# Input layer-norm statistics moved one slot earlier in the pipeline, with the ScalarE work inside a slot reordered

A Trainium2 kernel in raw Bass, reviewed for correctness before it was run.

## The reference

~~~python
import numpy as np
import jax
import jax.numpy as jnp
def _softmax(x, axis=-1):
    return jax.nn.softmax(x, axis=axis)
def _gelu(x):
    return jax.nn.gelu(x, approximate=True)
def _silu(x):
    return jax.nn.silu(x)
def _sigmoid(x):
    return jax.nn.sigmoid(x)
def _layernorm(x, axis=-1, eps=1e-05):
    m = jnp.mean(x, axis=axis, keepdims=True)
    v = jnp.var(x, axis=axis, keepdims=True)
    return (x - m) / jnp.sqrt(v + eps)
def _scatter_add(tgt, idx, src, axis=0):
    return tgt.at[idx].add(src)
def _segment_sum(src, seg, n):
    return jax.ops.segment_sum(src, seg, n)
kernel_name = 'mk_adj_preln_d1_adj_r2_758b52'
def setup_inputs(seed: int=0):
    np.random.seed(seed)
    _w = jnp.asarray
    def _rec_inputs():
        import jax
        import jax.numpy as jnp
        _gk = jax.random.key(seed)
        x = -0.0002928 + 1 * jax.random.normal(jax.random.fold_in(_gk, 1), (64, 128, 256), jnp.float32)
        _a = jax.random.bernoulli(jax.random.fold_in(_gk, 2), 0.125, (64, 128, 128))
        _a = jnp.logical_or(_a, jnp.swapaxes(_a, -1, -2))
        _a = jnp.logical_or(_a, jnp.eye(128, dtype=bool))
        adj = _a.astype(jnp.int32)
        return (x, adj)
    x, adj = _rec_inputs()
    def _L0_gnn_setup():
        import jax, jax.numpy as jnp
        import numpy as np
        L = 3
        D = 256
        B, N = (8, 512)
        EPS = 1e-05
        def layernorm(x, gamma, beta):
            mu = jnp.mean(x, axis=-1, keepdims=True)
            var = jnp.var(x, axis=-1, keepdims=True)
            return (x - mu) * jax.lax.rsqrt(var + EPS) * gamma + beta
        key = jax.random.key(seed)
        ks = jax.random.split(key, 12)
        s = 1.0 / np.sqrt(D)
        node_features = jax.random.normal(ks[0], (B, N, D), dtype=jnp.float32)
        adjacency_matrix = jax.random.randint(ks[1], (B, N, N), 0, 2, dtype=jnp.int32)
        return {'node_features': node_features, 'adjacency_matrix': adjacency_matrix, 'attn_w': jax.random.normal(ks[2], (L, 2 * D), dtype=jnp.float32) * (1.0 / np.sqrt(2 * D)), 'attn_b': jax.random.normal(ks[3], (L,), dtype=jnp.float32) * 0.01, 'W1': jax.random.normal(ks[4], (L, D, 4 * D), dtype=jnp.float32) * s, 'b1': jnp.zeros((L, 4 * D), dtype=jnp.float32), 'W2': jax.random.normal(ks[5], (L, 4 * D, D), dtype=jnp.float32) * (1.0 / np.sqrt(4 * D)), 'b2': jnp.zeros((L, D), dtype=jnp.float32), 'g1': jnp.ones((L, D), dtype=jnp.float32), 'beta1': jnp.zeros((L, D), dtype=jnp.float32), 'g2': jnp.ones((L, D), dtype=jnp.float32), 'beta2': jnp.zeros((L, D), dtype=jnp.float32)}
    _L0_gnn_all = _L0_gnn_setup()
    _L0_gnn_in = {k: v for k, v in _L0_gnn_all.items() if k in ('attn_w', 'attn_b', 'W1', 'b1', 'W2', 'b2', 'g1', 'beta1', 'g2', 'beta2')}
    del _L0_gnn_all
    return {'x': x, 'adj': adj, 'L0_gnn_attn_w': _L0_gnn_in['attn_w'], 'L0_gnn_attn_b': _L0_gnn_in['attn_b'], 'L0_gnn_W1': _L0_gnn_in['W1'], 'L0_gnn_b1': _L0_gnn_in['b1'], 'L0_gnn_W2': _L0_gnn_in['W2'], 'L0_gnn_b2': _L0_gnn_in['b2'], 'L0_gnn_g1': _L0_gnn_in['g1'], 'L0_gnn_beta1': _L0_gnn_in['beta1'], 'L0_gnn_g2': _L0_gnn_in['g2'], 'L0_gnn_beta2': _L0_gnn_in['beta2']}
def reference(x, adj, L0_gnn_attn_w, L0_gnn_attn_b, L0_gnn_W1, L0_gnn_b1, L0_gnn_W2, L0_gnn_b2, L0_gnn_g1, L0_gnn_beta1, L0_gnn_g2, L0_gnn_beta2):
    import jax
    import jax.numpy as jnp
    def _L0_gnn_ref(node_features, adjacency_matrix, attn_w, attn_b, W1, b1, W2, b2, g1, beta1, g2, beta2):
        import jax, jax.numpy as jnp
        import numpy as np
        L = 3
        D = 256
        B, N = (8, 512)
        EPS = 1e-05
        def layernorm(x, gamma, beta):
            mu = jnp.mean(x, axis=-1, keepdims=True)
            var = jnp.var(x, axis=-1, keepdims=True)
            return (x - mu) * jax.lax.rsqrt(var + EPS) * gamma + beta
        n = adjacency_matrix.shape[-1]
        mask = adjacency_matrix.astype(jnp.float32) + jnp.eye(n, dtype=jnp.float32) > 0
        x = node_features
        d = x.shape[-1]
        for l in range(attn_w.shape[0]):
            si = x @ attn_w[l, :d]
            sj = x @ attn_w[l, d:]
            scores = si[:, :, None] + sj[:, None, :] + attn_b[l]
            scores = jnp.where(scores >= 0, scores, 0.2 * scores)
            scores = jnp.where(mask, scores, -jnp.inf)
            attn = jax.nn.softmax(scores, axis=-1)
            agg = jnp.einsum('bij,bjd->bid', attn, x)
            h = layernorm(x + agg, g1[l], beta1[l])
            ff = jax.nn.gelu(h @ W1[l] + b1[l], approximate=False) @ W2[l] + b2[l]
            x = layernorm(h + ff, g2[l], beta2[l])
        return x
    h = jnp.maximum(_layernorm(x, axis=-1), 0.0)
    x = x + _L0_gnn_ref(h, adj, L0_gnn_attn_w, L0_gnn_attn_b, L0_gnn_W1, L0_gnn_b1, L0_gnn_W2, L0_gnn_b2, L0_gnn_g1, L0_gnn_beta1, L0_gnn_g2, L0_gnn_beta2)
    return x
_drawn_inputs = setup_inputs
def setup_inputs(seed=0):
    import zlib
    import numpy as np
    out = dict(_drawn_inputs(seed))
    spreads = {'L0_gnn_b1': (0.0, 0.1),
     'L0_gnn_b2': (0.0, 0.1),
     'L0_gnn_g1': (1.0, 0.2),
     'L0_gnn_beta1': (0.0, 0.1),
     'L0_gnn_g2': (1.0, 0.2),
     'L0_gnn_beta2': (0.0, 0.1)}
    factors = {'L0_gnn_attn_b': 174.29}
    for name, (base, spread) in spreads.items():
        noise = np.random.default_rng([zlib.crc32(name.encode()), seed]).standard_normal(out[name].shape)
        drawn = base * np.exp(spread * noise) if base else spread * noise
        out[name] = jnp.asarray(drawn.astype(out[name].dtype))
    for name, factor in factors.items():
        out[name] = (out[name] * factor).astype(out[name].dtype)
    return out
~~~

## The kernel before

This version passed the check below.

~~~python
from collections import namedtuple
from contextlib import ExitStack
import concourse.bass as bass
from concourse import mybir
F32 = mybir.dt.float32
F32R = mybir.dt.float32r
I32 = mybir.dt.int32
ALU = mybir.AluOpType
ACT = mybir.ActivationFunctionType
AX_X = mybir.AxisListType.X
P = 128
GG = 4
TOK = GG * P
EPS = 1e-5
SLOPE = 0.2
BIG = 1e30
LOOP_FROM, LOOP_TO = 10, 43
HRING = 6
GRING = 4
HBANKS = 3
Item = namedtuple("Item", "l g q before")
def build(nc, x, adj, attn_w, attn_b, W1, b1, W2, b2, g1, beta1, g2, beta2, out):
    G, N, D = x.shape
    L, _, H = W1.shape
    assert N == P and D == 2 * P and G % GG == 0
    NG = G // GG
    KD = D // P
    C = H // P
    LAST = 3 * (NG - 1) + 4 * (L - 1)
    def exists(s):
        return s >= 0 and 0 <= s // L - s % L < NG
    def ordinal(s):
        return sum(exists(t) for t in range(s))
    def item(s):
        if not exists(s):
            return None
        return Item(s % L, s // L - s % L, ordinal(s), ordinal(s - 4) if s % L else None)
    def loop_item(s, k):
        first, second = item(s), item(s + L)
        assert second.g == first.g + 1 and second.q == first.q + L
        linear = s % L and second.before == first.before + L
        before = k * L + first.before if linear else None
        return Item(s % L, k + first.g, k * L + first.q, before)
    def for_all_slots(eng, slot, first):
        for s in range(first, LOOP_FROM):
            slot(s, lambda d: item(s + d))
        with eng.Fori(0, (LOOP_TO - LOOP_FROM) // L) as k:
            for s in range(LOOP_FROM, LOOP_FROM + L):
                slot(s, lambda d: loop_item(s + d, k))
        for s in range(LOOP_TO, LAST + 2):
            slot(s, lambda d: item(s + d))
    def wait(eng, sem, n):
        if not isinstance(n, int) or n > 0:
            eng.wait_ge(sem, n)
    with ExitStack() as ctx:
        def sb(name, shape, dt=F32):
            return ctx.enter_context(nc.sbuf_tensor(name, shape, dt))
        def sem(name):
            return ctx.enter_context(nc.semaphore(name))
        w1hi = sb("w1hi", [P, L, KD, H], F32R)
        w1lo = sb("w1lo", [P, L, KD, H], F32R)
        w2hi = sb("w2hi", [P, L, C, D], F32R)
        w2lo = sb("w2lo", [P, L, C, D], F32R)
        hid_hi = sb("hid_hi", [P, HRING, TOK], F32R)
        hid_lo = sb("hid_lo", [P, HRING, TOK], F32R)
        gel = sb("gel", [P, GRING, TOK])
        ht32 = sb("ht32", [P, L, KD, TOK])
        ht_hi = sb("ht_hi", [P, KD, TOK], F32R)
        ht_lo = sb("ht_lo", [P, KD, TOK], F32R)
        xs = sb("xs", [P, L, GG, D])
        y2t = sb("y2t", [P, KD, TOK])
        stage = sb("stage", [P, 2, H])
        xres = stage[:, 0, :].rearrange("p (g d) -> p g d", g=GG)
        xout = stage[:, 1, :].rearrange("p (g d) -> p g d", g=GG)
        xraw = sb("xraw", [P, GG, D])
        adji = sb("adji", [P, L, GG, P], I32)
        scores = sb("scores", [P, 2, GG * P])
        pen = scores[:, 0].rearrange("p (g j) -> p g j", g=GG)
        sc = scores[:, 1].rearrange("p (g j) -> p g j", g=GG)
        junk = scores[:].rearrange("p a b -> p (a b)").bitcast(mybir.dt.bfloat16).rearrange(
            "p (n d) -> p n d", d=D)
        E = sb("E", [P, GG, P])
        ET = sb("ET", [P, GG, P])
        ident = sb("ident", [P, P])
        diag = sb("diag", [P, P])
        fence = sb("fence", [P, 1])
        attn_rows = sb("attn_rows", [P, L, 2, D])
        ln2_rows = sb("ln2_rows", [P, 2, L, D])
        attn_bias = sb("attn_bias", [P, L])
        NV = L * (C + 3 * KD)
        vec_rows = sb("vec_rows", [NV, P])
        vec = sb("vec", [P, NV])
        dots = sb("dots", [P, 2, GG])
        si = sb("si", [P, GG])
        mx = sb("mx", [P, GG])
        zm = sb("zm", [P, GG])
        mrow = sb("mrow", [P, GG])
        negm = sb("negm", [P, GG])
        den = sb("den", [P, GG])
        rden = sb("rden", [P, GG])
        halfs = sb("halfs", [P, GG])
        st = {n: sb(f"st{n}", [P, GG, 6]) for n in "012"}
        mv = {n: sb(f"mv{n}", [P, GG, 2]) for n in "012"}
        ve = {n: sb(f"ve{n}", [P, GG]) for n in "012"}
        rstd = {n: sb(f"rstd{n}", [P, GG]) for n in "012"}
        nmr = {n: sb(f"nmr{n}", [P, GG]) for n in "02"}
        def b1c(l, c): return vec[:, l * C + c:l * C + c + 1]
        def dcol(n, l, m):
            at = L * C + (n * L + l) * KD + m
            return vec[:, at:at + 1]
        def b2c(l, m): return dcol(0, l, m)
        def g1c(l, m): return dcol(1, l, m)
        def beta1c(l, m): return dcol(2, l, m)
        hbank = [ctx.enter_context(nc.psum_tensor(f"hbank{i}", [P, TOK], F32)) for i in range(HBANKS)]
        acc = [ctx.enter_context(nc.psum_tensor(f"acc{i}", [P, TOK], F32)) for i in range(KD)]
        turn = [ctx.enter_context(nc.psum_tensor(f"turn{i}", [P, TOK], F32)) for i in range(2)]
        sbank = ctx.enter_context(nc.psum_tensor("sbank", [P, TOK], F32))
        const_in = sem("const_in")
        const_set = sem("const_set")
        vec_turned = sem("vec_turned")
        vec_ready = sem("vec_ready")
        w_in = [sem(f"w_in{i}") for i in range(2)]
        w_hi = sem("w_hi")
        w_lo = sem("w_lo")
        adj_in = [sem(f"adj_in{l}") for l in range(L)]
        xraw_in = sem("xraw_in")
        xres_in = sem("xres_in")
        out_in_dram = sem("out_in_dram")
        ffn1_n = sem("ffn1_n")
        ffn2_n = sem("ffn2_n")
        agg_n = sem("agg_n")
        ytok_n = sem("ytok_n")
        sjb_n = sem("sjb_n")
        et_n = sem("et_n")
        zt_n = sem("zt_n")
        y2t_n = sem("y2t_n")
        pen_n = sem("pen_n")
        dots_n = sem("dots_n")
        si_n = sem("si_n")
        mask_n = sem("mask_n")
        mx_n = sem("mx_n")
        zm_n = sem("zm_n")
        mrow_n = sem("mrow_n")
        negm_n = sem("negm_n")
        z_n = sem("z_n")
        score_n = sem("score_n")
        rden_n = sem("rden_n")
        y1_n = sem("y1_n")
        z1_n = sem("z1_n")
        htlo_n = sem("htlo_n")
        st_n = {n: sem(f"st{n}_n") for n in "012"}
        mv_n = {n: sem(f"mv{n}_n") for n in "012"}
        ve_n = {n: sem(f"ve{n}_n") for n in "012"}
        nmr_n = {n: sem(f"nmr{n}_n") for n in "02"}
        lo_n = sem("lo_n")
        gelu_n = sem("gelu_n")
        hi_n = sem("hi_n")
        z2_n = sem("z2_n")
        ht32_n = sem("ht32_n")
        hthi_n = sem("hthi_n")
        exp_n = sem("exp_n")
        et_sb = sem("et_sb")
        x0_n = sem("x0_n")
        rstd_n = {n: sem(f"rstd{n}_n") for n in "012"}
        gam_n = sem("gam_n")
        x_n = sem("x_n")
        out_ready = sem("out_ready")
        block = ctx.enter_context(nc.Block())
        def group(t, g):
            return t.rearrange("(n g) p d -> n p g d", g=GG)[g]
        halves = [(l, w, h) for l in range(L) for w in range(2) for h in range(2)]
        def half_in_dram(l, w, h):
            if w == 0:
                return W1[l, h * P:(h + 1) * P, :]
            return W2[l].rearrange("(h c p) d -> h p c d", h=2, p=P)[h]
        def half_on_chip(parts, l, w, h):
            t = parts[w]
            return t[:, l, h, :] if w == 0 else t[:, l, h * (C // 2):(h + 1) * (C // 2), :]
        def half_staged(n, w):
            t = stage[:, n % 2, :]
            return t if w == 0 else t.rearrange("p (c d) -> p c d", d=D)
        @block.sync
        def _(sp):
            rows = 0
            for t, pieces in ((b1, C), (b2, KD), (g1, KD), (beta1, KD)):
                n = L * pieces
                sp.dma_start(vec_rows[rows:rows + n, :], t.rearrange("l (c p) -> (l c) p", p=P)).then_inc(const_in, 16)
                rows += n
            sp.dma_start(attn_rows[:], attn_w.rearrange("l (t d) -> l t d", t=2).partition_broadcast(P)).then_inc(const_in, 16)
            sp.dma_start(ln2_rows[:, 0], g2.partition_broadcast(P)).then_inc(const_in, 16)
            sp.dma_start(ln2_rows[:, 1], beta2.partition_broadcast(P)).then_inc(const_in, 16)
            sp.dma_start(attn_bias[:], attn_b.partition_broadcast(P)).then_inc(const_in, 16)
            def load_xraw(i, done):
                wait(sp, x0_n, done)
                sp.dma_start(xraw[:], group(x, i.g)).then_inc(xraw_in, 16)
            def load_adj(i, done):
                wait(sp, pen_n, done)
                sp.dma_start(adji[:, i.l], group(adj, i.g)).then_inc(adj_in[i.l], 16)
            def load_weights(n):
                l, w, h = halves[n]
                wait(sp, w_lo, n - 1)
                sp.dma_start(half_staged(n, w), half_in_dram(l, w, h)).then_inc(w_in[n % 2], 16)
            load_xraw(item(0), 0)
            for s in (0, 4, 8):
                if exists(s):
                    load_adj(item(s), 0)
            for n in range(4):
                load_weights(n)
            load_xraw(item(3), GG)
            def slot(s, at):
                if s % L == 1 and at(5):
                    load_xraw(at(5), GG * at(5).g)
                if s % L == 1 and at(1):
                    wait(sp, out_ready, at(1).g)
                    sp.dma_start(xres, group(x, at(1).g)).then_inc(xres_in, 16)
                if at(4) and at(1):
                    load_adj(at(4), at(1).q + 1 if at(1) else 0)
                if s in (1, 2):
                    for n in range(4 * s, 4 * s + 4):
                        load_weights(n)
                if s == 6:
                    sp.wait_ge(w_lo, len(halves))
                if s % L == 0 and at(-1):
                    wait(sp, out_ready, at(-1).g + 1)
                    sp.dma_start(group(out, at(-1).g), xout).then_inc(out_in_dram, 16)
            for_all_slots(sp, slot, -1)
            sp.wait_ge(out_in_dram, 16 * NG)
        @block.gpsimd
        def _(pool):
            pool.memset(ident[:], 0.0).then_inc(const_set, 1)
            pool.memset(diag[:], -BIG).then_inc(const_set, 1)
            pool.memset(halfs[:], -0.5).then_inc(const_set, 1)
            pool.wait_ge(const_set, 3)
            for t, fill in ((ident, 1.0), (diag, BIG)):
                pool.affine_select(out=t[:], in_=t[:], compare_op=ALU.not_equal, fill=fill, base=0,
                                   pattern=[[-1, P]], channel_multiplier=1).then_inc(const_set, 1)
            pool.wait_ge(const_set, 5)
            pool.wait_ge(const_in, 16 * 8)
            def make_rstd(n, q):
                pool.wait_ge(ve_n[n], q + 1)
                pool.tensor_tensor(rstd[n][:], ve[n][:], halfs[:], ALU.pow).then_inc(rstd_n[n], 1)
            def next_x(i):
                t = xs[:, i.l + 1] if i.l < L - 1 else xout
                pool.wait_ge(z2_n, GG * (i.q + 1))
                pool.tensor_tensor(t, t, ln2_rows[:, 0, i.l].unsqueeze(1).to_broadcast([P, GG, D]),
                                   ALU.mult).then_inc(gam_n, 1)
                pool.wait_ge(gam_n, i.q + 1)
                pool.tensor_tensor(t, t, ln2_rows[:, 1, i.l].unsqueeze(1).to_broadcast([P, GG, D]),
                                   ALU.add).then_inc(x_n, 1)
                if i.l == L - 1:
                    pool.wait_ge(x_n, i.q + 1)
                    pool.wait_ge(xres_in, 16 * (i.g + 1))
                    pool.tensor_tensor(t, t, xres, ALU.add).then_inc(out_ready, 1)
            def slot(s, at):
                if at(1):
                    wait(pool, z1_n, GG * at(1).q)
                    make_rstd("1", at(1).q)
                if at(-1):
                    wait(pool, z2_n, GG * at(-1).q)
                    make_rstd("2", at(-1).q)
                    next_x(at(-1))
                if s % L == 0 and at(3):
                    wait(pool, x0_n, GG * at(3).g)
                    make_rstd("0", at(3).g)
            for_all_slots(pool, slot, -3)
        @block.vector
        def _(dve):
            dve.wait_ge(const_in, 16 * 8)
            dve.wait_ge(vec_turned, 1)
            dve.tensor_copy(vec[:], sbank[:, 0:NV]).then_inc(vec_ready, 1)
            dve.wait_ge(vec_ready, 1)
            def split_weights(l):
                for n in range(4 * l, 4 * l + 4):
                    dve.wait_ge(w_hi, n + 1)
                    dve.tensor_tensor(half_on_chip((w1lo, w2lo), *halves[n]), half_staged(n, halves[n][1]),
                                      half_on_chip((w1hi, w2hi), *halves[n]).bitcast(F32),
                                      ALU.subtract).then_inc(w_lo, 1)
            def stats(n, q, src, ready=None, per=1):
                for g in range(GG):
                    if ready and g % per == 0:
                        dve.wait_ge(ready, (GG // per) * q + g // per + 1)
                    dve.bn_stats(st[n][:, g], src(g)).then_inc(st_n[n], 1)
                dve.wait_ge(st_n[n], GG * (q + 1))
                dve.memset(fence[:], 0.0)
                for g in range(GG):
                    dve.bn_aggr(mv[n][:, g], st[n][:, g]).then_inc(mv_n[n], 1)
                dve.wait_ge(mv_n[n], GG * (q + 1))
                dve.tensor_scalar(ve[n][:], mv[n][:, :, 1], EPS, None, ALU.add).then_inc(ve_n[n], 1)
            def minus_mean(n, q):
                dve.wait_ge(rstd_n[n], q + 1)
                dve.scalar_tensor_tensor(out=nmr[n][:], in0=mv[n][:, :, 0], scalar=-1.0, in1=rstd[n][:],
                                         op0=ALU.mult, op1=ALU.mult).then_inc(nmr_n[n], 1)
            def split(i, c):
                hi, lo, g32 = hid_hi[:, c % HRING], hid_lo[:, c % HRING], gel[:, c % GRING]
                if c >= HRING:
                    dve.wait_ge(ffn2_n, C * i.q + c - HRING + 1)
                dve.wait_ge(hi_n, C * i.q + c + 1)
                dve.tensor_tensor(lo, g32, hi.bitcast(F32), ALU.subtract).then_inc(lo_n, 1)
            def residual(i):
                wait(dve, ytok_n, 2 * i.q)
                dve.wait_ge(ffn2_n, C * (i.q + 1))
                for m in range(KD):
                    dve.scalar_tensor_tensor(out=y2t[:, m], in0=acc[m][:], scalar=b2c(i.l, m),
                                             in1=ht32[:, i.l, m], op0=ALU.add, op1=ALU.add).then_inc(y2t_n, 1)
            def node_dots(i):
                if i.l == 0:
                    dve.wait_ge(x0_n, GG * (i.g + 1))
                else:
                    dve.wait_ge(x_n, i.before + 1)
                wait(dve, sjb_n, i.q)
                wait(dve, exp_n, GG * i.q)
                for t in (1, 0):
                    for g in range(GG):
                        last = dve.tensor_tensor_reduce(junk[:, GG * t + g], xs[:, i.l, g], attn_rows[:, i.l, t], 1.0, 0.0,
                                                        ALU.mult, ALU.add, dots[:, t, g:g + 1])
                last.then_inc(dots_n, 1)
            def add_bias(i):
                dve.wait_ge(dots_n, i.q + 1)
                dve.tensor_scalar(si[:], dots[:, 0], attn_bias[:, i.l:i.l + 1], None, ALU.add).then_inc(si_n, 1)
            def penalty(i):
                dve.wait_ge(adj_in[i.l], 16 * (i.g + 1))
                dve.wait_ge(dots_n, i.q + 1)
                dve.scalar_tensor_tensor(out=pen[:], in0=adji[:, i.l], scalar=2 * BIG,
                                         in1=diag[:].unsqueeze(1).to_broadcast([P, GG, P]),
                                         op0=ALU.mult, op1=ALU.add).then_inc(pen_n, 1)
            def masked(i):
                dve.wait_ge(pen_n, i.q + 1)
                dve.wait_ge(sjb_n, i.q + 1)
                dve.tensor_tensor(sc[:], pen[:], sbank[:].rearrange("p (g j) -> p g j", g=GG),
                                  ALU.min).then_inc(mask_n, 1)
                dve.wait_ge(mask_n, i.q + 1)
                dve.tensor_reduce(mx[:], sc[:], AX_X, ALU.max).then_inc(mx_n, 1)
                dve.wait_ge(si_n, i.q + 1)
                dve.wait_ge(mx_n, i.q + 1)
                dve.tensor_tensor(sc[:], sc[:], si[:].unsqueeze(2).to_broadcast([P, GG, P]),
                                  ALU.add).then_inc(z_n, 1)
                dve.tensor_tensor(zm[:], mx[:], si[:], ALU.add).then_inc(zm_n, 1)
            def leaky(i):
                dve.wait_ge(z_n, i.q + 1)
                dve.scalar_tensor_tensor(out=sc[:], in0=sc[:], scalar=SLOPE, in1=sc[:],
                                         op0=ALU.mult, op1=ALU.max).then_inc(score_n, 1)
                dve.wait_ge(zm_n, i.q + 1)
                dve.scalar_tensor_tensor(out=mrow[:], in0=zm[:], scalar=SLOPE, in1=zm[:],
                                         op0=ALU.mult, op1=ALU.max).then_inc(mrow_n, 1)
                dve.wait_ge(mrow_n, i.q + 1)
                dve.tensor_scalar(negm[:], mrow[:], -1.0, None, ALU.mult).then_inc(negm_n, 1)
            def attend(i):
                dve.wait_ge(exp_n, GG * (i.q + 1))
                dve.reciprocal(rden[:], den[:]).then_inc(rden_n, 1)
                dve.wait_ge(rden_n, i.q + 1)
                for g in range(GG):
                    if g % 2 == 0:
                        dve.wait_ge(agg_n, 2 * i.q + g // 2 + 1)
                    dve.scalar_tensor_tensor(out=xs[:, i.l, g], in0=acc[g // 2][:, (g % 2) * D:(g % 2 + 1) * D],
                                             scalar=rden[:, g:g + 1], in1=xs[:, i.l, g],
                                             op0=ALU.mult, op1=ALU.add).then_inc(y1_n, 1)
            def norm1(i):
                dve.wait_ge(rstd_n["1"], i.q + 1)
                for g in range(GG):
                    dve.tensor_scalar(xs[:, i.l, g], xs[:, i.l, g], mv["1"][:, g, 0:1], rstd["1"][:, g:g + 1],
                                      ALU.subtract, ALU.mult).then_inc(z1_n, 1)
            def h_low(i, f):
                for m in range(KD):
                    dve.wait_ge(hthi_n, KD * i.q + m + 1)
                    if f and m == 0:
                        dve.wait_ge(ffn1_n, C * (f.q + 1))
                    dve.tensor_tensor(ht_lo[:, m], ht32[:, i.l, m], ht_hi[:, m].bitcast(F32),
                                      ALU.subtract).then_inc(htlo_n, 1)
            def slot(s, at):
                f, t, b, a = at(0), at(-1), at(1), at(2)
                p = at(3) if s % L == 0 else None
                if t: residual(t)
                if a: node_dots(a)
                if b: attend(b)
                if a: penalty(a)
                if b:
                    stats("1", b.q, lambda g: xs[:, b.l, g], y1_n)
                if f:
                    split(f, 0)
                    split(f, 1)
                if t:
                    stats("2", t.q, lambda g: turn[g // 2][:, (g % 2) * D:(g % 2 + 1) * D], ytok_n, 2)
                if b: norm1(b)
                if a: add_bias(a)
                if t: minus_mean("2", t.q)
                if f: split(f, 2)
                if a: masked(a)
                if f: split(f, 3)
                if a: leaky(a)
                if p:
                    dve.wait_ge(xraw_in, 16 * (p.g + 1))
                    stats("0", p.g, lambda g: xraw[:, g])
                if f:
                    split(f, 4)
                    split(f, 5)
                if b: h_low(b, f)
                if p: minus_mean("0", p.g)
                if f:
                    split(f, 6)
                    split(f, 7)
                if s in (-1, 1, 2):
                    split_weights(max(s, 0))
            for_all_slots(dve, slot, -3)
        @block.scalar
        def _(act):
            act.wait_ge(vec_ready, 1)
            def round_weights(l):
                for n in range(4 * l, 4 * l + 4):
                    act.wait_ge(w_in[n % 2], 16 * (n // 2 + 1))
                    act.copy(half_on_chip((w1hi, w2hi), *halves[n]), half_staged(n, halves[n][1])).then_inc(w_hi, 1)
            def gelu(i, c):
                act.wait_ge(ffn1_n, C * i.q + c + 1)
                wait(act, lo_n, C * i.q + c - GRING + 1)
                act.activation(gel[:, c % GRING], hbank[c % HBANKS][:], ACT.Gelu, bias=b1c(i.l, c)).then_inc(gelu_n, 1)
            def high(i, c):
                act.wait_ge(gelu_n, C * i.q + c + 1)
                if c < HRING:
                    wait(act, ffn2_n, C * i.q)
                else:
                    act.wait_ge(ffn2_n, C * i.q + c - HRING + 1)
                act.copy(hid_hi[:, c % HRING], gel[:, c % GRING]).then_inc(hi_n, 1)
            def norm2(i, f):
                t = xs[:, i.l + 1] if i.l < L - 1 else xout
                act.wait_ge(nmr_n["2"], i.q + 1)
                if f and i.l < L - 1:
                    act.wait_ge(zt_n, KD * (f.q + 1))
                if i.l == L - 1:
                    wait(act, out_in_dram, 16 * i.g)
                for g in range(GG):
                    act.activation(t[:, g], turn[g // 2][:, (g % 2) * D:(g % 2 + 1) * D], ACT.Identity,
                                   bias=nmr["2"][:, g:g + 1], scale=rstd["2"][:, g:g + 1]).then_inc(z2_n, 1)
            def h_high(i, f):
                for m in range(KD):
                    act.wait_ge(zt_n, KD * i.q + m + 1)
                    act.activation(ht32[:, i.l, m], turn[m][:], ACT.Identity, bias=beta1c(i.l, m),
                                   scale=g1c(i.l, m)).then_inc(ht32_n, 1)
                for m in range(KD):
                    act.wait_ge(ht32_n, KD * i.q + m + 1)
                    if f and m == 0:
                        act.wait_ge(ffn1_n, C * (f.q + 1))
                    act.copy(ht_hi[:, m], ht32[:, i.l, m]).then_inc(hthi_n, 1)
            def exps(i):
                act.wait_ge(score_n, i.q + 1)
                act.wait_ge(negm_n, i.q + 1)
                wait(act, et_n, i.q)
                wait(act, rden_n, i.q)
                for g in range(GG):
                    act.activation(E[:, g], sc[:, g], ACT.Exp, bias=negm[:, g:g + 1],
                                   accum_out=den[:, g:g + 1]).then_inc(exp_n, 1)
            def et_out(i):
                act.wait_ge(et_n, i.q + 1)
                wait(act, agg_n, 2 * i.q)
                act.copy(ET[:].rearrange("p g j -> p (g j)"), sbank[:]).then_inc(et_sb, 1)
            def first_x(i, f):
                act.wait_ge(nmr_n["0"], i.g + 1)
                if f:
                    act.wait_ge(zt_n, KD * (f.q + 1))
                for g in range(GG):
                    act.activation(xs[:, 0, g], xraw[:, g], ACT.Relu, bias=nmr["0"][:, g:g + 1],
                                   scale=rstd["0"][:, g:g + 1]).then_inc(x0_n, 1)
            def slot(s, at):
                f, t, b, a = at(0), at(-1), at(1), at(2)
                p = at(3) if s % L == 0 else None
                if f:
                    for c in range(6):
                        gelu(f, c)
                        if c: high(f, c - 1)
                if t: norm2(t, f)
                if f:
                    gelu(f, 6)
                    high(f, 5)
                    gelu(f, 7)
                    high(f, 6)
                if b: h_high(b, f)
                if f: high(f, 7)
                if p: first_x(p, f)
                if a: exps(a)
                if a: et_out(a)
                if s in (-1, 1, 2):
                    round_weights(max(s, 0))
            for_all_slots(act, slot, -3)
        @block.tensor
        def _(pe):
            pe.wait_ge(const_in, 16 * 8)
            pe.wait_ge(const_set, 5)
            pe.transpose(sbank[:, 0:NV], vec_rows[:], ident[0:NV, 0:NV]).then_inc(vec_turned, 1)
            pe.wait_ge(vec_ready, 1)
            def ffn1(i, c):
                if c == 0:
                    pe.wait_ge(htlo_n, KD * (i.q + 1))
                wait(pe, gelu_n, C * i.q + max(c - HBANKS + 1, 0))
                at_c = slice(c * P, (c + 1) * P)
                for k in range(KD):
                    for n, (w, v) in enumerate(((w1hi, ht_hi), (w1hi, ht_lo), (w1lo, ht_hi))):
                        mm = pe.matmul(hbank[c % HBANKS][:], w[:, i.l, k, at_c], v[:, k],
                                       start=k == 0 and n == 0, stop=k == KD - 1 and n == 2)
                mm.then_inc(ffn1_n, 1)
            def ffn2(i, c):
                pe.wait_ge(lo_n, C * i.q + c + 1)
                for n, (w, v) in enumerate(((w2hi, hid_hi), (w2hi, hid_lo), (w2lo, hid_hi))):
                    for m in range(KD):
                        mm = pe.matmul(acc[m][:], w[:, i.l, c, m * P:(m + 1) * P], v[:, c % HRING],
                                       start=c == 0 and n == 0, stop=c == C - 1 and n == 2)
                mm.then_inc(ffn2_n, 1)
            def aggregate(i, t):
                if t:
                    pe.wait_ge(y2t_n, KD * (t.q + 1))
                pe.wait_ge(et_sb, i.q + 1)
                for g in range(GG):
                    mm = pe.matmul(acc[g // 2][:, (g % 2) * D:(g % 2 + 1) * D], ET[:, g], xs[:, i.l, g],
                                   start=True, stop=True)
                    if g % 2:
                        mm.then_inc(agg_n, 1)
            def y2_back(i):
                pe.wait_ge(y2t_n, KD * (i.q + 1))
                for g in range(GG):
                    for m in range(KD):
                        mm = pe.transpose(turn[g // 2][:, (g % 2) * D + m * P:(g % 2) * D + (m + 1) * P],
                                          y2t[:, m, g * P:(g + 1) * P], ident[:])
                    if g % 2:
                        mm.then_inc(ytok_n, 1)
            def sj_rows(i):
                pe.wait_ge(dots_n, i.q + 1)
                wait(pe, et_sb, i.q)
                for g in range(GG):
                    mm = pe.transpose(sbank[:, g * P:(g + 1) * P], dots[:, 1, g:g + 1].to_broadcast([P, P]), ident[:])
                mm.then_inc(sjb_n, 1)
            def z1_turn(i, t):
                pe.wait_ge(z1_n, GG * (i.q + 1))
                if t:
                    pe.wait_ge(z2_n, GG * (t.q + 1))
                for m in range(KD):
                    for g in range(GG):
                        mm = pe.transpose(turn[m][:, g * P:(g + 1) * P], xs[:, i.l, g, m * P:(m + 1) * P], ident[:])
                    mm.then_inc(zt_n, 1)
            def e_turn(i):
                pe.wait_ge(exp_n, GG * (i.q + 1))
                for g in range(GG):
                    mm = pe.transpose(sbank[:, g * P:(g + 1) * P], E[:, g], ident[:])
                mm.then_inc(et_n, 1)
            def slot(s, at):
                f, t, b, a = at(0), at(-1), at(1), at(2)
                if s == 0:
                    pe.wait_ge(w_lo, 4)
                if s == 4:
                    pe.wait_ge(w_lo, 4 * L)
                if f:
                    ffn1(f, 0)
                    ffn1(f, 1)
                if b: aggregate(b, t)
                if t: y2_back(t)
                if f:
                    for c in range(2, 6):
                        ffn1(f, c)
                if a: sj_rows(a)
                if f:
                    ffn1(f, 6)
                    ffn1(f, 7)
                    if b:
                        pe.wait_ge(y1_n, GG * (b.q + 1))
                    elif t:
                        pe.wait_ge(y2t_n, KD * (t.q + 1))
                    ffn2(f, 0)
                    ffn2(f, 1)
                if b: z1_turn(b, t)
                if f:
                    for c in range(2, 6):
                        ffn2(f, c)
                if a: e_turn(a)
                if f:
                    ffn2(f, 6)
                    ffn2(f, 7)
            for_all_slots(pe, slot, -3)
_INS = ["x", "adj"] + ["L0_gnn_" + n for n in
                       ("attn_w", "attn_b", "W1", "b1", "W2", "b2", "g1", "beta1", "g2", "beta2")]
def kernel(**inputs):
    import numpy as np
    import concourse.bacc as bacc
    from concourse.bass_utils import run_bass_kernel_spmd as run
    nc = bacc.Bacc("TRN2", target_bir_lowering=False, num_devices=1)
    arrays, args = {}, []
    for name in _INS:
        a = np.ascontiguousarray(inputs[name])
        arrays[f"in_{name}_dram"] = a
        args.append(nc.dram_tensor(f"in_{name}_dram", a.shape, mybir.dt.from_np(a.dtype), kind="ExternalInput").ap())
    shape = arrays["in_x_dram"].shape
    args.append(nc.dram_tensor("out_dram", shape, F32, kind="ExternalOutput").ap())
    build(nc, *args)
    return run(nc, [arrays], core_ids=[0]).results[0]["out_dram"]
~~~

## The change

The layer norm that opens each group's pipeline is split over two slots. VectorE and GpSimd compute its mean, rstd and -mean*rstd at the end of slot 3g-4, so ScalarE can apply the normalisation and relu early in slot 3g-3, ahead of norm2, without waiting. ScalarE also runs the softmax exponentials before the two h_high passes, so that TensorE gets E for its transposes sooner. The four compute engines start one slot earlier, at -4, to give group 0 its statistics.

~~~diff
--- before.py
+++ after.py
@@ -258,12 +258,12 @@
                 if at(-1):
                     wait(pool, z2_n, GG * at(-1).q)
                     make_rstd("2", at(-1).q)
                     next_x(at(-1))
-                if s % L == 0 and at(3):
-                    wait(pool, x0_n, GG * at(3).g)
-                    make_rstd("0", at(3).g)
-            for_all_slots(pool, slot, -3)
+                if s % L == L - 1 and at(4):
+                    wait(pool, x0_n, GG * at(4).g)
+                    make_rstd("0", at(4).g)
+            for_all_slots(pool, slot, -4)
         @block.vector
         def _(dve):
             dve.wait_ge(const_in, 16 * 8)
             dve.wait_ge(vec_turned, 1)
@@ -367,9 +367,9 @@
                     dve.tensor_tensor(ht_lo[:, m], ht32[:, i.l, m], ht_hi[:, m].bitcast(F32),
                                       ALU.subtract).then_inc(htlo_n, 1)
             def slot(s, at):
                 f, t, b, a = at(0), at(-1), at(1), at(2)
-                p = at(3) if s % L == 0 else None
+                p = at(4) if s % L == L - 1 else None
                 if t: residual(t)
                 if a: node_dots(a)
                 if b: attend(b)
                 if a: penalty(a)
@@ -386,22 +386,23 @@
                 if f: split(f, 2)
                 if a: masked(a)
                 if f: split(f, 3)
                 if a: leaky(a)
-                if p:
-                    dve.wait_ge(xraw_in, 16 * (p.g + 1))
-                    stats("0", p.g, lambda g: xraw[:, g])
                 if f:
                     split(f, 4)
                     split(f, 5)
                 if b: h_low(b, f)
-                if p: minus_mean("0", p.g)
                 if f:
                     split(f, 6)
                     split(f, 7)
+                if p:
+                    dve.wait_ge(xraw_in, 16 * (p.g + 1))
+                    wait(dve, x0_n, GG * p.g)
+                    stats("0", p.g, lambda g: xraw[:, g])
+                    minus_mean("0", p.g)
                 if s in (-1, 1, 2):
                     split_weights(max(s, 0))
-            for_all_slots(dve, slot, -3)
+            for_all_slots(dve, slot, -4)
         @block.scalar
         def _(act):
             act.wait_ge(vec_ready, 1)
             def round_weights(l):
@@ -464,22 +465,22 @@
                 if f:
                     for c in range(6):
                         gelu(f, c)
                         if c: high(f, c - 1)
+                if p: first_x(p, f)
                 if t: norm2(t, f)
                 if f:
                     gelu(f, 6)
                     high(f, 5)
                     gelu(f, 7)
                     high(f, 6)
+                    high(f, 7)
+                if a: exps(a)
                 if b: h_high(b, f)
-                if f: high(f, 7)
-                if p: first_x(p, f)
-                if a: exps(a)
                 if a: et_out(a)
                 if s in (-1, 1, 2):
                     round_weights(max(s, 0))
-            for_all_slots(act, slot, -3)
+            for_all_slots(act, slot, -4)
         @block.tensor
         def _(pe):
             pe.wait_ge(const_in, 16 * 8)
             pe.wait_ge(const_set, 5)
@@ -569,9 +570,9 @@
                 if a: e_turn(a)
                 if f:
                     ffn2(f, 6)
                     ffn2(f, 7)
-            for_all_slots(pe, slot, -3)
+            for_all_slots(pe, slot, -4)
 _INS = ["x", "adj"] + ["L0_gnn_" + n for n in
                        ("attn_w", "attn_b", "W1", "b1", "W2", "b2", "g1", "beta1", "g2", "beta2")]
 def kernel(**inputs):
     import numpy as np
~~~

## The check

The check is the build for the chip, then a run in the instruction-level simulator with its race detector on. The run must end, and the outputs must be finite and agree with the reference within bounds. The ways it can end:

A. it passes
B. a data race: two accesses to the same memory (SBUF, PSUM or DRAM) that nothing orders, a PSUM bank conflict among them
C. a semaphore race: a wait that different increments can meet, or an increment or clear that is not ordered with a wait and can change what the wait sees
D. deadlock or hang: instructions wait on each other for ever, whether the build finds the cycle, the simulator stops, or the run times out
E. NaN or inf turns up in an output or on the way
F. wrong values: finite, but they differ from the reference by more than the check allows
G. a read of memory that was never written or still holds another tile's data, or an access out of bounds
H. the build refuses the kernel: no space, an operand or instruction that the hardware rules do not allow, or a check of the builder such as low-precision accumulation
I. the chip stops the program with an error

## The review, before the run

**Index map.** Layer l of group g sits at slot 3g+4l. VectorE and GpSimd now use `at(4)` when `s % L == L - 1`. ScalarE's `p = at(3) if s % L == 0` is unchanged. Both name a layer-0 item: statistics for group g fall in slot 3g-4 and `first_x` in slot 3g-3. Group 0 is handled in slots -4 and -3. In the loop, s=11 with d=4 gives item 15, up to item 45 at k=10, and all of these exist. In the tail, slot 44 asks for item 48, which does not exist. Every group gets its statistics once.

**Least trusted: start-up, slot -1.** In Python `-1 % 3 == 2`, so VectorE now has p = item(3), group 1, in slot -1. Before the change this work fell in slot 0. The order at the end of VectorE's slot is now:
- `dve.wait_ge(xraw_in, 16 * (p.g + 1))`, which is 32 here;
- the statistics and `minus_mean`;
- only then `if s in (-1, 1, 2): split_weights(max(s, 0))`.

The SP queue is unchanged. It issues `load_xraw(item(0), 0)`, the adjacency loads, then `for n in range(4): load_weights(n)`, and only after that `load_xraw(item(3), GG)`. `load_weights` waits with `wait(sp, w_lo, n - 1)`. For n=0 and n=1 nothing is waited for; n=2 needs w_lo >= 1 and n=3 needs w_lo >= 2.

The only increments of `w_lo` are in `split_weights`, and its first call is the one in slot -1. So:
- SP stops at n=2, waiting for w_lo >= 1. `xraw_in` stays at 16, from group 0 alone.
- VectorE stops in slot -1, waiting for xraw_in >= 32. It never reaches `split_weights(0)`, and w_lo stays 0.

This is a closed cycle. Nothing else increments either semaphore, and both queues run in order. The other engines then stop too:
- ScalarE in `round_weights(0)` waits for the third weight half, w_in[0] >= 32.
- GpSimd in `make_rstd("0", 1)` waits for ve_n["0"] >= 2.
- TensorE in slot 0 waits for `pe.wait_ge(w_lo, 4)`.

The old order avoided this because slot -1 had no p; the weights were split first, and group 1 was needed only in slot 0.

**Could something fail earlier?** Slots -4 to -2 involve group 0 only.
- Statistics of group 0: xraw_in >= 16 arrives from the first load. `stats`, `make_rstd` and `minus_mean` chain through st_n, mv_n, ve_n, rstd_n and nmr_n.
- `first_x` in slot -3 waits for nmr_n["0"] >= 1. `node_dots` in slot -2 waits for x0_n >= 4.
- In slot -1, attend, norm1, `z1_turn`, `h_high` and `h_low` of item 0 keep their waits and can finish.

No new unordered access appears there.

**Steady state, had it started.**
- mv, ve and nmr of "0" are overwritten only after `wait(dve, x0_n, GG * p.g)`. GpSimd has the same wait before rstd. Safe.
- xraw for group g is loaded in SP slot 3g-5, before its use in slot 3g-4. At s=1, SP issues item 6's load ahead of that slot's weights, so slot 2 does not repeat the cycle.
- `first_x` before norm2 still waits for `zt_n` of f before overwriting xs[:, 0]. Safe.
- `exps` before `h_high`: VectorE issues `leaky(a)` before `h_low(b)`, so score_n does not depend on hthi_n. No cycle.
- `high(f, 7)` is earlier but has the same waits.

**Numerics, layouts and PSUM.** No arithmetic, shape, dtype or bank assignment has changed. The operands are those of the passing version, so the build has nothing new to refuse.

Chances: A 3%, B 1%, C 1%, D 93%, E 0%, F 1%, G 0.5%, H 0.5%, I 0%.
Forecast: D.

## The result

The version deadlocked.

~~~text
DeadlockException: Deadlock detected!
simulate(): machine quiescent with 19 timeline(s) still parked — deadlock:
  core 0 I-216: parked on SemWait { wait: SyncWait { sync_type: semaphore, id: 142, ant_name: Some("ve0_n"), wait_mode: sem_ge_imm, wait_value: Some(2), wait_reg: None }, receive_overhead_ns: 35 }
  core 0 I-218: parked on DeviceAcquire { device: Engine { engine: Pool, component: WAIT_STAGE }, role: OTHER, parts: DeviceParts { mask: 65535, mode: 0 } }
  core 0 I-220: parked on DeviceAcquire { device: Engine { engine: Pool, component: WAIT_STAGE }, role: OTHER, parts: DeviceParts { mask: 65535, mode: 0 } }
  core 0 I-222: parked on DeviceAcquire { device: Engine { engine: Pool, component: WAIT_STAGE }, role: OTHER, parts: DeviceParts { mask: 65535, mode: 0 } }
  core 0 I-224: parked on DeviceAcquire { device: Engine { engine: Pool, component: WAIT_STAGE }, role: OTHER, parts: DeviceParts { mask: 65535, mode: 0 } }
  core 0 I-2645: parked on SemWait { wait: SyncWait { sync_type: semaphore, id: 104, ant_name: Some("w_in0"), wait_mode: sem_ge_imm, wait_value: Some(32), wait_reg: None }, receive_overhead_ns: 8 }
  core 0 I-2647: parked on DeviceAcquire { device: Engine { engine: Activation, component: WAIT_STAGE }, role: OTHER, parts: DeviceParts { mask: 65535, mode: 0 } }
  core 0 I-2649: parked on DeviceAcquire { device: Engine { engine: Activation, component: WAIT_STAGE }, role: OTHER, parts: DeviceParts { mask: 65535, mode: 0 } }
  core 0 I-2651: parked on DeviceAcquire { device: Engine { engine: Activation, component: WAIT_STAGE }, role: OTHER, parts: DeviceParts { mask: 65535, mode: 0 } }
  core 0 I-2653: parked on DeviceAcquire { device: Engine { engine: Activation, component: WAIT_STAGE }, role: OTHER, parts: DeviceParts { mask: 65535, mode: 0 } }
  core 0 I-2655: parked on DeviceAcquire { device: Engine { engine: Activation, component: WAIT_STAGE }, role: OTHER, parts: DeviceParts { mask: 65535, mode: 0 } }
  core 0 I-2657: parked on DeviceAcquire { device: Engine { engine: Activation, component: WAIT_STAGE }, role: OTHER, parts: DeviceParts { mask: 65535, mode: 0 } }
  core 0 I-2659: parked on DeviceAcquire { device: Engine { engine: Activation, component: WAIT_STAGE }, role: OTHER, parts: DeviceParts { mask: 65535, mode: 0 } }
  core 0 I-2661: parked on DeviceAcquire { device: Engine { engine: Activation, component: WAIT_STAGE }, role: OTHER, parts: DeviceParts { mask: 65535, mode: 0 } }
[cut]
~~~

## The repair

A later version passed the same check. Against the failing version:

~~~diff
--- before.py
+++ after.py
@@ -204,9 +204,11 @@
             for s in (0, 4, 8):
                 if exists(s):
                     load_adj(item(s), 0)
-            for n in range(4):
-                load_weights(n)
+            load_weights(0)
+            load_weights(1)
             load_xraw(item(3), GG)
+            load_weights(2)
+            load_weights(3)
             def slot(s, at):
                 if s % L == 1 and at(5):
                     load_xraw(at(5), GG * at(5).g)
~~~

## Why

The fault is a cycle between the SP queue and the VectorE queue during start-up. It comes from moving group 1's opening statistics from slot 0 to slot -1.

**The VectorE side, in code order.** `p = at(4) if s % L == L - 1 else None` selects item(3) at s = -1, because `-1 % 3` is 2 in Python. That is group 1. In this slot the new block stands before the weight split:
- `dve.wait_ge(xraw_in, 16 * (p.g + 1))`, which is 32;
- the statistics and `minus_mean("0", p.g)`;
- then `if s in (-1, 1, 2): split_weights(max(s, 0))`, the first call to `split_weights`. That function holds every increment of `w_lo`.

**The SP side, in code order.** `load_xraw(item(0), 0)` brings `xraw_in` to 16. Then come `for n in range(4): load_weights(n)` and, after it, `load_xraw(item(3), GG)`. `wait(sp, w_lo, n - 1)` asks for nothing at n = 0 and 1, for 1 at n = 2, and for 2 at n = 3. The wait is needed because `stage[:, n % 2, :]` is used again.

**The cycle.** SP stands at n = 2 and needs `w_lo` >= 1. That increment lies in VectorE's queue behind the wait for `xraw_in` >= 32. The load that would raise `xraw_in` to 32 lies in SP's queue behind n = 2. Before the change, slot -1 split the weights with no such wait in front, and group 1 was first needed in slot 0.

**The tool's message.** Pool waits for `ve0_n` >= 2. Only `make_rstd("0", 1)` asks for that value, and VectorE would raise `ve0_n` after the `xraw_in` wait. Activation waits for `w_in0` >= 32. In `round_weights` that is n = 2, the very half SP has not loaded. Both engines shown are victims. The SP and VectorE lines are not in the part of the message shown, so their places follow from the code.

**The repair.** It moves one line: `load_xraw(item(3), GG)` now comes after `load_weights(1)` and before `load_weights(2)`. The moved load still waits for x0_n >= 4. ScalarE raises that in slot -3 through `first_x`, ahead of `round_weights(0)` in slot -1, so it needs no split weights. `xraw_in` then reaches 32, VectorE passes its statistics and reaches `split_weights(0)`, and `w_lo` lets n = 2 and n = 3 through. Splitting `range(4)` into separate calls only makes room for the move.

This is a cure. No wait is weakened or removed, and group 1's load is now issued ahead of the first load that waits for split weights. The later version passed.

The rest of the failing change has nothing to do with the fault: the reordering of `first_x`, `exps` and `high(f, 7)` on ScalarE, the start at -4, and the added `wait(dve, x0_n, GG * p.g)`. All of them stand unchanged in the version that passed. Running `split_weights` before the new block in VectorE's slot should also break the cycle; not run.

## On a chip

It would hang on a chip too: by the code, SP and VectorE each wait for an increment that lies behind the other's wait, and no timing can break that. The Trainium skill, "Debugging Trainium Hangs", names unsatisfiable semaphore waits as a usual cause of kernel hangs; no chip run is shown.

## The review in hindsight

The review was right in letter and cause. The deciding step was to evaluate the new condition at a negative slot, "In Python `-1 % 3 == 2`, so VectorE now has p = item(3), group 1, in slot -1", and then to lay the unchanged SP queue beside it and put numbers on `wait(sp, w_lo, n - 1)`. That showed `load_xraw(item(3), GG)` behind a wait that only `split_weights(0)` can meet.

Its two predictions that can be compared with the visible message match: Pool at ve_n["0"] >= 2 and ScalarE at w_in[0] >= 32. It also checked whether slot 2 repeats the cycle and found that SP issues item 6's load at s = 1, ahead of the weights of slot 1. The repaired version, which leaves that part alone, passed.

## What to carry to other kernels

When work is moved to an earlier pipeline slot, follow each of its inputs back to the queue that issues it, and check that the producer's queue can get that far without anything the consumer does later. Start-up slots need their own trace: evaluate slot conditions at negative indices, and walk the preloads, whose order is written outside the slot function. In a deadlock report, the engines that are listed may be victims, so follow each awaited semaphore back to the queue that should raise it.
